# A change to a kernel

A Trainium2 kernel in Tile for eight cores. Each change is traced through the code before it is run; then its result is given, and at the end why.

## The inputs

From the reference program:

~~~python
kernel_name = 'mk_adj_preln_d1_adj_r2_febfc6'
_drawn_inputs = setup_float32
def setup_float32(seed: int=0):
    np.random.seed(seed)
    _w = jnp.asarray
    def _rec_inputs():
        import jax
        import jax.numpy as jnp
        _gk = jax.random.key(0)
        x = -0.0005207 + 1.001 * jax.random.normal(jax.random.fold_in(_gk, 1), (4096, 128), jnp.float32)
        _w = (1.0 + jnp.arange(4096, dtype=jnp.float32)) ** (-0.5)
        _w = _w / _w.mean()
        _pij = jnp.clip(0.000976562 * _w[:, None] * _w[None, :], 0.0, 1.0)
        _a = jax.random.uniform(jax.random.fold_in(_gk, 2), (4096, 4096)) < _pij
        _a = jnp.logical_or(_a, jnp.eye(4096, dtype=bool))
        _af = _a.astype(jnp.float32)
        adj = _af
        return (x, adj)
    x, adj = _rec_inputs()
    def _L0_gnn_setup():
        import jax, jax.numpy as jnp
        import numpy as np
        EPS = 1e-08
        NEG = -10000000000.0
        def _l2norm(v):
            n = jnp.sqrt(jnp.sum(v * v, axis=-1, keepdims=True))
            return v / jnp.maximum(n, EPS)
        key = jax.random.key(0)
        k1, k2, k3 = jax.random.split(key, 3)
        N, M, D = (4096, 4096, 128)
        x = jax.random.normal(k1, (N, D), dtype=jnp.float32)
        y = jax.random.normal(k2, (M, D), dtype=jnp.float32)
        adj = (jax.random.uniform(k3, (N, M)) < 0.02).astype(jnp.float32)
        adj = adj.at[jnp.arange(N), jnp.arange(N) % M].set(1.0)
        return {'x': x, 'y': y, 'adj': adj}
    _L0_gnn_all = _L0_gnn_setup()
    _L0_gnn_in = {k: v for k, v in _L0_gnn_all.items() if k in ('y',)}
    del _L0_gnn_all
    return {'x': x, 'adj': adj, 'L0_gnn_y': _L0_gnn_in['y']}
def setup_float32(seed=0):
    import zlib
    import numpy as np
    out = dict(_drawn_inputs(seed))
    spreads = {}
    factors = {}
    for name, (base, spread) in spreads.items():
        noise = np.random.default_rng([zlib.crc32(name.encode()), seed]).standard_normal(out[name].shape)
        drawn = base * np.exp(spread * noise) if base else spread * noise
        out[name] = jnp.asarray(drawn.astype(out[name].dtype))
    for name, factor in factors.items():
        out[name] = (out[name] * factor).astype(out[name].dtype)
    return out
def setup_inputs():
    return {k: jnp.asarray(v).astype(jnp.bfloat16) for k, v in setup_float32(0).items()}
~~~

## The kernel

This version passes the check below.

~~~python
import math
from concourse import mybir
from concourse.libnrt import PhysicalAddress, get_dma_mask_from_physical, logical_to_physical_core_id
from concourse.masks import make_identity
BF = mybir.dt.bfloat16
F32 = mybir.dt.float32
ALU = mybir.AluOpType
ACTF = mybir.ActivationFunctionType
N, D, R = 4096, 128, 8
Q = N // R
J = Q // 128
T = N // 128
NY = 4
TY = T // NY
LC = NY - 1
TA = 4
GROUPS = (((0, 2), (2, 2), (4, 4)), ((0, 2), (2, 2), (4, 4)))
LAST = TY
HALF = LAST // 2
STEPS = T - LAST + 2 * HALF
NA = (T - LAST) // TA
TINY = 2.0 ** -60
def input_shard_spec():
    return {
        "x": (("core_a", "core_b", "hbm"), None),
        "adj": (("core_a", "core_b", "hbm"), None),
    }
def kernel(tc, ins, outs):
    nc = tc.nc
    with (
        tc.sbuf_pool(name="const", bufs=1) as cp,
        tc.sbuf_pool(name="work", bufs=10) as wp,
        tc.psum_pool(name="ps_acc", bufs=1) as pacc,
        tc.psum_pool(name="ps_s", bufs=3) as pss,
        tc.psum_pool(name="ps_m", bufs=2) as psm,
    ):
        with tc.manual_schedule():
            body(tc, nc, ins["x"], ins["adj"], ins["L0_gnn_y"], outs[0], cp, wp, pacc, pss, psm)
def body(tc, nc, x, adj, y, out, cp, wp, pacc, pss, psm):
    x_sb = cp.tile([128, J, D], BF, name="x_sb")
    kT = [cp.tile([128, 1, TY * 128], BF, name=f"kT{c}") for c in range(LC)]
    adjT = [cp.tile([128, TA, Q], BF, name=f"adjT{c}") for c in range(NA)]
    adjH = [cp.tile([128, LAST, 256], BF, name=f"adjH{h}") for h in range(2)]
    yb = [cp.tile([128, TY, D + 1], BF, name=f"yb{c}") for c in range(NY)]
    nc.sync.dma_start(out=x_sb[:].rearrange("p (h i) d -> p h i d", h=2),
                      in_=x[:, :].rearrange("(h p i) d -> p h i d", h=2, p=128))
    def load_keys(c):
        nc.sync.dma_start_transpose(out=kT[c][:], in_=y[c * TY * 128:(c + 1) * TY * 128, :])
    def load_mask(a):
        nc.sync.dma_start_transpose(out=adjT[a][:], in_=adj[:, a * TA * 128:(a + 1) * TA * 128])
    def load_rows(g):
        k, n = LC * TY + g * h0, h0
        nc.sync.dma_start(out=yb[LC][:, g * n:g * n + n, 0:D], in_=y[k * 128:(k + n) * 128, :].rearrange("(u p) d -> p u d", p=128))
    h0 = TY // 2
    nc.vector.memset(yb[LC][:, :, D:D + 1], 2.0)
    for c in range(LC):
        load_keys(c)
    load_mask(0)
    load_mask(1)
    load_rows(0)
    load_mask(2)
    load_rows(1)
    for a in range(3, NA):
        load_mask(a)
    for h in range(2):
        nc.sync.dma_start_transpose(out=adjH[h][:], in_=adj[h * 256:h * 256 + 256, NA * TA * 128:])
    nc.scalar.preload_act_table_set("natural_log_exp_and_others")
    zeros = cp.tile([128, Q], BF, name="zeros")
    nc.vector.memset(zeros[:], 0.0)
    every = [[cp.tile([128, n, 2, D], BF, name=f"every{h}{k}") for k, (_, n) in enumerate(GROUPS[h])] for h in range(2)]
    mine = [e[0][:, 0] for e in every]
    for e in every[0]:
        nc.vector.memset(e[:], 0.0)
    ident = cp.tile([128, 128], BF, name="ident")
    make_identity(nc, ident[:])
    ones = cp.tile([128, 1], BF, name="ones")
    nc.gpsimd.memset(ones[:], 1.0)
    mean_w = cp.tile([128, 128], BF, name="mean_w")
    nc.gpsimd.memset(mean_w[:], TINY / N)
    fall = cp.tile([128, D + 1], BF, name="fall")
    nc.gpsimd.memset(fall[:, D:D + 1], 2.0 * TINY)
    ln_half = cp.tile([128, 1], F32, name="ln_half")
    nc.gpsimd.memset(ln_half[:], -math.log(2.0))
    half = cp.tile([128, TY], F32, name="half")
    nc.gpsimd.memset(half[:], -0.5)
    for c in range(LC):
        nc.gpsimd.memset(yb[c][:, :, D:D + 1], 2.0)
    for e in every[1]:
        nc.gpsimd.memset(e[:], 0.0)
    st = cp.tile([128, J, 6], F32, name="st")
    mv = cp.tile([128, J, 2], F32, name="mv")
    veps = cp.tile([128, J], F32, name="veps")
    vs = cp.tile([128, J], F32, name="vs")
    ss = cp.tile([128, J], F32, name="ss")
    lnq = cp.tile([128, J], F32, name="lnq")
    rq = cp.tile([128, J], F32, name="rq")
    rstd = cp.tile([128, J], F32, name="rstd")
    cc = cp.tile([128, J, D], BF, name="cc")
    cs = cp.tile([128, J, D], BF, name="cs")
    qn = cp.tile([128, J, D], BF, name="qn")
    qT = cp.tile([128, 2, 128, 2], BF, name="qT")
    sq = [cp.tile([128, TY * 128], BF, name=f"sq{c}") for c in range(LC)]
    kn = cp.tile([128, TY, D], BF, name="kn")
    knT = cp.tile([128, TY, 128], BF, name="knT")
    ssn = cp.tile([128, TY], F32, name="ssn")
    lnk = cp.tile([128, 2 * TY], F32, name="lnk")
    sqn = cp.tile([128, TY, D], BF, name="sqn")
    misc = pacc.tile([128, 512], F32, name="misc")
    ssk, ymb = misc[:, 0:T], misc[:, 128:128 + D]
    kn_ps = misc[:, 256:512].bitcast(BF).rearrange("p (u k) -> p u k", k=128)
    ssm = cp.tile([128, T], F32, name="ssm")
    rk = cp.tile([128, T], F32, name="rk")
    banks = [pacc.tile([128, 512], F32, name=f"acc{h}") for h in range(2)]
    accA, accB = (b[:, 0:2 * (D + 1)].rearrange("p (i d) -> p i d", i=2) for b in banks)
    acc = [accA[:, 0], accA[:, 1], accB[:, 0], accB[:, 1]]
    base = cp.tile([128, J, D], F32, name="base")
    ysum = cp.tile([128, TA, D], F32, name="ysum")
    ysv = cp.tile([128, TA, D], BF, name="ysv")
    ysumb = cp.tile([128, D], BF, name="ysumb")
    z = cp.tile([128, J], F32, name="z")
    zd = cp.tile([128, J, 128], BF, name="zd")
    r = cp.tile([128, J], F32, name="r")
    yps, ss_, es, ps_ = {}, {}, {}, {}
    done, ahead, exped = 0, 3, 0
    def warm(n):
        w = pss.tile([128, Q], F32, name="s_ps", tag="s")
        for _ in range(n):
            nc.tensor.matmul(w[:], zeros[:, 0:128], zeros[:], start=True, stop=True)
    def square(c, eng, lo=0, hi=TY):
        s = slice(lo * 128, hi * 128)
        eng.tensor_mul(sq[c][:, s], kT[c][:, 0, s], kT[c][:, 0, s])
    def key_sums(c, lo=0, hi=TY):
        for u in range(lo, hi):
            t = c * TY + u
            nc.tensor.matmul(ssk[:, t:t + 1], sq[c][:, u * 128:(u + 1) * 128], ones[:], start=True, stop=True)
    def key_floor(c, lo=0, hi=TY):
        s = slice(c * TY + lo, c * TY + hi)
        nc.vector.tensor_scalar(ssm[:, s], ssn[:, lo:hi] if c == LC else ssk[:, s], 1e-16, None, ALU.max)
    def key_norms(c, lo=0, hi=TY):
        s = slice(c * TY + lo, c * TY + hi)
        key_floor(c, lo, hi)
        nc.gpsimd.tensor_tensor(rk[:, s], ssm[:, s], half[:, 0:hi - lo], ALU.pow)
    def late_norms(lo, hi):
        nonlocal exped
        nc.scalar.activation(lnk[:, 0:hi - lo], ssm[:, lo:hi], ACTF.Ln)
        exped += 1
        exps(exped)
        nc.scalar.activation(rk[:, lo:hi], lnk[:, 0:hi - lo], ACTF.Exp, scale=-0.5)
    def y_transpose(c, lo=0, hi=TY):
        if lo == 0 and c < 2:
            yps[c] = psm.tile([128, TY, 128], BF, name="yps", tag="m")
        elif lo == 0:
            yps[c] = banks[c - 2][:].bitcast(BF).rearrange("p (u d) -> p u d", u=TY)
        for u in range(lo, hi):
            nc.tensor.transpose(yps[c][:, u, :], kT[c][:, 0, u * 128:(u + 1) * 128], ident[:])
    def y_evac(c, lo=0, hi=TY):
        nc.vector.tensor_copy(yb[c][:, lo:hi, 0:D], yps[c][:, lo:hi, :])
    def y_half(c, i):
        return yb[c][:, i * TA:(i + 1) * TA, 0:D]
    def sum_y(c, i):
        nc.gpsimd.tensor_add(ysum[:], ysum[:], y_half(c, i))
    def row_sums(u):
        v = yb[LC][:, u, 0:D]
        nc.vector.scalar_tensor_tensor(sqn[:, u], v, 1.0, v, ALU.mult, ALU.mult, accum_out=ssn[:, u:u + 1])
    def scale_rows(g):
        u = slice(g * h0, g * h0 + h0)
        nc.gpsimd.tensor_mul(kn[:, u], yb[LC][:, u, 0:D], rk[:, LC * TY:][:, u].unsqueeze(2).broadcast_to([128, h0, D]))
    def row_transpose(g):
        for u in range(h0):
            nc.tensor.transpose(kn_ps[:, u], kn[:, g * h0 + u, :], ident[:])
    def row_evac(g):
        nc.vector.tensor_copy(knT[:, g * h0:g * h0 + h0], kn_ps)
    warm(8)
    square(0, nc.gpsimd, 0, h0)
    def query_norm(h):
        c = slice(2 * h, 2 * h + 2)
        nc.vector.tensor_max(ss[:, c], ss[:, c], vs[:, c])
        nc.scalar.activation(lnq[:, c], ss[:, c], ACTF.Ln, scale=65536.0)
    def query_scale(h):
        c = slice(2 * h, 2 * h + 2)
        nc.scalar.activation(rq[:, c], lnq[:, c], ACTF.Exp, scale=-0.5)
    for h in range(2):
        for j in (2 * h, 2 * h + 1):
            nc.vector.bn_stats(st[:, j, :], x_sb[:, j, :])
        for j in (2 * h, 2 * h + 1):
            nc.vector.bn_aggr(mv[:, j, :], st[:, j, :])
        for j in (2 * h, 2 * h + 1):
            nc.vector.tensor_scalar(cc[:, j, :], x_sb[:, j, :], mv[:, j, 0:1], 0.0, ALU.subtract, ALU.max)
            if j == 2:
                query_norm(0)
            if j < 3:
                nc.scalar.activation(cs[:, j, :], cc[:, j, :], ACTF.Square, accum_out=ss[:, j:j + 1])
        nc.vector.tensor_scalar(vs[:, 2 * h:2 * h + 2], mv[:, 2 * h:2 * h + 2, 1], 1e-5, 1e-16, ALU.add, ALU.mult)
    query_scale(0)
    nc.vector.scalar_tensor_tensor(cs[:, 3, :], cc[:, 3, :], 1.0, cc[:, 3, :], ALU.mult, ALU.mult, accum_out=ss[:, 3:4])
    y_transpose(0, 0, 6)
    key_sums(0, 0, h0)
    query_norm(1)
    query_scale(1)
    y_transpose(0, 6, TY)
    qps = [pss.tile([128, 2 * J, 128], BF, name="qps", tag="s") for _ in range(2)]
    y_transpose(1)
    nc.vector.tensor_scalar(qn[:, 0, :], cc[:, 0, :], rq[:, 0:1], None, ALU.mult)
    key_norms(0, 0, h0)
    for j in range(1, J):
        nc.vector.tensor_scalar(qn[:, j, :], cc[:, j, :], rq[:, j:j + 1], None, ALU.mult)
        if j == 1:
            nc.vector.tensor_scalar_add(veps[:], mv[:, :, 1], 1e-5)
    for j in range(J):
        nc.tensor.transpose(qps[j // 2][:, j % 2, :], qn[:, j, :], ident[:])
    square(0, nc.vector, h0, TY)
    nc.scalar.activation(qT[:, 0].rearrange("d p i -> d i p"), qps[0][:, 0:2], ACTF.Copy, scale=256.0)
    nc.vector.tensor_scalar(qT[:, 1], qps[1][:, 0:2].rearrange("d i p -> d p i"), 256.0, None, ALU.mult)
    square(1, nc.gpsimd, 0, h0)
    nc.scalar.activation(rstd[:], veps[:], ACTF.Ln)
    nc.scalar.activation(rstd[:], rstd[:], ACTF.Exp, scale=-0.5, bias=ln_half[:])
    qTf = qT[:].rearrange("d h p i -> d (h p i)")
    def unit(t):
        v = t - (T - LAST)
        return v // HALF, T - LAST + 2 * (v % HALF)
    def scores(t):
        pool, tag = (psm, "m") if t >= 4 and (t - 4) % 5 in (0, 4) else (pss, "s")
        s_ps = pool.tile([128, Q], F32, name="s_ps", tag=tag)
        if t < T - LAST:
            u = t % TY
            nc.tensor.matmul(s_ps[:], kT[t // TY][:, 0, u * 128:(u + 1) * 128], qTf, start=True, stop=True)
        else:
            h, k = unit(t)
            for m in range(2):
                nc.tensor.matmul(s_ps[:, m * 256:m * 256 + 256], knT[:, k % TY + m], qTf[:, h * 256:h * 256 + 256], start=True, stop=True)
        ss_[t] = s_ps
    def exps(t):
        es[t] = wp.tile([128, Q], BF, name="e")
        ps_[t] = wp.tile([128, 2, 128, 2], BF, name="p")
        nc.scalar.activation(es[t][:], ss_[t][:], ACTF.Exp, scale=rk[:, t:t + 1] if t < T - LAST else 1.0)
    def mask(t):
        p = ps_[t][:].rearrange("k m p i -> k m (p i)")
        if t < T - LAST:
            a = adjT[t // TA][:, t % TA].rearrange("k (m q) -> k m q", m=2)
        else:
            h, k = unit(t)
            a = adjH[h][:, k - T + LAST:k - T + LAST + 2]
        nc.vector.tensor_mul(p, es[t][:].rearrange("k (m q) -> k m q", m=2), a)
    def pv(t):
        for m in range(2):
            h, k = (m, t) if t < T - LAST else unit(t)
            if t >= T - LAST:
                k += m
            for i in range(2):
                nc.tensor.matmul(acc[2 * h + i], ps_[t][:, m, :, i], yb[k // TY][:, k % TY, :],
                                 start=(t == 0 and i == 0), stop=(k == T - 1), skip_group_check=True)
    def residual(j):
        nc.vector.scalar_tensor_tensor(base[:, j, :], cc[:, j, :], rstd[:, j:j + 1], x_sb[:, j, :], ALU.mult, ALU.add)
    def empty_rows():
        for h, a in enumerate((accA, accB)):
            nc.vector.tensor_scalar(z[:, 2 * h:2 * h + 2], a[:, :, D], 1e-6, None, ALU.is_lt)
    def finish(j):
        nc.vector.scalar_tensor_tensor(mine[j // 2][:, j % 2], acc[j][:, 0:D], r[:, j:j + 1], base[:, j, :], ALU.mult, ALU.add)
    es[0] = wp.tile([128, Q], BF, name="e")
    ps_[0] = wp.tile([128, 2, 128, 2], BF, name="p")
    s0 = [pss.tile([128, Q], F32, name="s_ps", tag="s") for _ in range(2)]
    for h in range(2):
        nc.tensor.matmul(s0[h][:, 0:256], kT[0][:, 0, 0:128], qTf[:, h * 256:h * 256 + 256], start=True, stop=True)
        nc.scalar.activation(es[0][:, h * 256:h * 256 + 256], s0[h][:, 0:256], ACTF.Exp, scale=rk[:, 0:1])
        if not h:
            key_sums(0, h0, TY)
            y_transpose(2)
    scores(1)
    scores(2)
    scores(3)
    y_evac(0)
    key_norms(0, h0, TY)
    y_evac(2)
    square(2, nc.gpsimd, 0, h0)
    def lead(t):
        nonlocal ahead, exped
        while ahead < min(STEPS - 1, t + (4 if t < 4 or 24 < t < 27 else 5 if t < 25 else 3)):
            ahead += 1
            scores(ahead)
        while exped < min(STEPS - 1, t + 1):
            exped += 1
            exps(exped)
    for t in range(STEPS - HALF):
        lead(t)
        mask(t)
        if t == 0:
            square(1, nc.vector, h0, TY)
        if t in (1, 2):
            y_evac(1, (t - 1) * h0, t * h0)
        for u in {5: (0,), 6: (1,), 7: (2,), 8: (3,), 9: (4,), 10: (5, 6), 11: (7,)}.get(t, ()):
            row_sums(u)
        if t == 8:
            key_floor(2)
            key_floor(LC, 0, h0)
            sum_y(1, 0)
        if t == 10:
            late_norms(2 * TY, LC * TY + h0)
            scale_rows(0)
            sum_y(1, 1)
        if t == 12:
            key_floor(LC, h0, TY)
        if t == 14:
            late_norms(LC * TY + h0, T)
            scale_rows(1)
            sum_y(LC, 1)
        if t in (14, 18):
            row_transpose((t - 14) // 4)
        if t in (15, 19):
            row_evac((t - 15) // 4)
        if t == 14:
            nc.vector.tensor_add(ysv[:], y_half(2, 0), y_half(2, 1))
        if t == 17:
            nc.vector.tensor_add(ysv[:], ysv[:], y_half(LC, 0))
        if t == 18:
            nc.gpsimd.tensor_add(ysum[:], ysum[:], ysv[:])
            nc.gpsimd.tensor_add(ysum[:, 0:2], ysum[:, 0:2], ysum[:, 2:4])
            nc.gpsimd.tensor_add(ysumb[:], ysum[:, 0], ysum[:, 1])
            nc.gpsimd.tensor_mul(zd[:], ident[:].unsqueeze(1).broadcast_to([128, J, 128]), z[:].unsqueeze(2).broadcast_to([128, J, 128]))
        while done < t - (1 if t < 4 or t > 19 else 2) + 1:
            pv(done)
            done += 1
            if done == 15:
                empty_rows()
        if t == 1:
            key_sums(1)
            key_norms(1)
            square(2, nc.gpsimd, h0, TY)
            nc.gpsimd.tensor_add(ysum[:], y_half(0, 0), y_half(0, 1))
        if t == 7:
            key_sums(2)
        if 20 <= t < 20 + J:
            residual(t - 20)
        if t == 23:
            nc.tensor.matmul(ymb, mean_w[:], ysumb[:], start=True, stop=True)
        if t == 25:
            nc.vector.tensor_copy(fall[:, 0:D], ymb)
    def fallback(j):
        nc.tensor.matmul(acc[j], zd[:, j, :], fall[:], start=False, stop=False, skip_group_check=True)
    o = out[:, :].rearrange("(r h p i) d -> h p r i d", p=128, h=2, i=2)
    with tc.collective(replica_groups=[list(range(R))], shared_outs=[e[:, int(not k):] for ev in every for k, e in enumerate(ev)], sems=sum(map(len, GROUPS)),
                       alternate_barrier_sems=True) as cc_:
        fallback(0)
        fallback(1)
        pv(STEPS - HALF - 1)
        for t in range(STEPS - HALF, STEPS):
            lead(t)
            mask(t)
            if t == STEPS - HALF:
                fallback(2)
                fallback(3)
            if t == STEPS - HALF + 1:
                nc.vector.reciprocal(r[:, 0:2], accA[:, :, D])
                finish(0)
            if t == STEPS - 1:
                finish(1)
            pv(t)
        nc.vector.reciprocal(r[:, 2:4], accB[:, :, D])
        finish(2)
        finish(3)
        for arm in tc.SwitchCoreId([mybir.EngineType.Pool, mybir.EngineType.SP], n=256):
            rank = arm.logical % R
            chip = [logical_to_physical_core_id(arm.logical - rank + i, arm.node_id_4, trn_type="TRN2") for i in range(R)]
            masks = [get_dma_mask_from_physical(p, chip[0]) for p in chip]
            sems = iter(cc_.sems)
            pieces = [(every[h][k], *g, next(sems)) for h in range(2) for k, g in enumerate(GROUPS[h])]
            if rank:
                to = PhysicalAddress.from_phys(chip[0])
                for h in range(2):
                    for e, first, n, sem in pieces[h * len(GROUPS[0]):][:len(GROUPS[h])]:
                        if first <= rank < first + n:
                            for i in range(2):
                                cc_.remote_dma(e[:, rank - first, i], mine[h][:, i], remote_sem=sem, pid=to.pnc, routing_id=to.rid,
                                               dma_engine_mask=masks[rank])
            else:
                cc_.wait_entry_barrier(synchronizes=[e[:, int(not first):] for e, first, *_ in pieces])
                for e, first, n, sem in pieces:
                    lo = int(not first)
                    cc_.wait_inc(sem, 2 * sum(m.bit_count() for m in masks[first + lo:first + n]), acquire=[e[:, lo:]])
                for h in range(2):
                    for e, first, n, sem in pieces[h * len(GROUPS[0]):][:len(GROUPS[h])]:
                        nc.sync.dma_start(out=o[h][:, first:first + n], in_=e[:])
~~~

## The check

Each version is built for the chip and then run in the instruction-level simulator with its race detector on. The run must end, and the outputs must be finite and agree with the reference within bounds. A version can fail by a data race, a semaphore race, a deadlock, NaN or inf, wrong values, a read of memory that it has not written, or a refusal by the build. The simulator fills memory that was never written with NaN and refuses most reads of bytes that still belong to an earlier tile. Tile gives a tile its slot at its first write; tiles of one tag take their slots in the order in which the code first writes them, while other ready work may be reordered; a deadlock over slots is found when the kernel is built.

## Change 1, to the kernel above

~~~diff
--- before.py
+++ after.py
@@ -57,10 +57,11 @@
         load_keys(c)
     load_mask(0)
     load_mask(1)
+    load_mask(2)
     load_rows(0)
-    load_mask(2)
+    load_mask(3)
     load_rows(1)
-    for a in range(3, NA):
+    for a in range(4, NA):
         load_mask(a)
     for h in range(2):
         nc.sync.dma_start_transpose(out=adjH[h][:], in_=adj[h * 256:h * 256 + 256, NA * TA * 128:])
@@ -287,29 +288,30 @@
             square(1, nc.vector, h0, TY)
         if t in (1, 2):
             y_evac(1, (t - 1) * h0, t * h0)
-        for u in {5: (0,), 6: (1,), 7: (2,), 8: (3,), 9: (4,), 10: (5, 6), 11: (7,)}.get(t, ()):
+        for u in {10: (0,), 11: (1,), 12: (2,), 13: (3,), 15: (4,), 16: (5, 6), 17: (7,)}.get(t, ()):
             row_sums(u)
         if t == 8:
             key_floor(2)
-            key_floor(LC, 0, h0)
             sum_y(1, 0)
         if t == 10:
-            late_norms(2 * TY, LC * TY + h0)
+            late_norms(2 * TY, LC * TY)
+        if t == 13:
+            key_norms(LC, 0, h0)
             scale_rows(0)
             sum_y(1, 1)
-        if t == 12:
+        if t == 17:
             key_floor(LC, h0, TY)
-        if t == 14:
+        if t == 18:
             late_norms(LC * TY + h0, T)
             scale_rows(1)
             sum_y(LC, 1)
-        if t in (14, 18):
-            row_transpose((t - 14) // 4)
-        if t in (15, 19):
-            row_evac((t - 15) // 4)
+        if t in (17, 21):
+            row_transpose((t - 17) // 4)
+        if t in (18, 22):
+            row_evac((t - 18) // 4)
         if t == 14:
             nc.vector.tensor_add(ysv[:], y_half(2, 0), y_half(2, 1))
-        if t == 17:
+        if t == 16:
             nc.vector.tensor_add(ysv[:], ysv[:], y_half(LC, 0))
         if t == 18:
             nc.gpsimd.tensor_add(ysum[:], ysum[:], ysv[:])
@@ -328,8 +330,8 @@
             nc.gpsimd.tensor_add(ysum[:], y_half(0, 0), y_half(0, 1))
         if t == 7:
             key_sums(2)
-        if 20 <= t < 20 + J:
-            residual(t - 20)
+        if 4 <= t < 4 + J:
+            residual(t - 4)
         if t == 23:
             nc.tensor.matmul(ymb, mean_w[:], ysumb[:], start=True, stop=True)
         if t == 25:
~~~

### Trace

1. The hunks, in order.
 - Loads: `load_mask(2)` goes ahead of `load_rows(0)`, `load_mask(3)` ahead of `load_rows(1)`, and the rest become `range(4, NA)`. Touches `adjT[2]`, `adjT[3]`, `yb[3]`.
 - `row_sums`: from t = 5..11 to t = 10..13 and 15..17. Touches `sqn`, `ssn`.
 - t == 8 loses `key_floor(LC, 0, h0)`. t == 10 becomes `late_norms(2 * TY, LC * TY)`. t == 13 gains `key_norms(LC, 0, h0)`, and takes `scale_rows(0)` and `sum_y(1, 1)`. Touches `ssm`, `rk`, `lnk`, `kn`, `ysum`.
 - `key_floor(LC, h0, TY)`: 12 to 17. `late_norms(LC * TY + h0, T)`, `scale_rows(1)`, `sum_y(LC, 1)`: 14 to 18.
 - `row_transpose`: (14, 18) to (17, 21). `row_evac`: (15, 19) to (18, 22). Touches `kn_ps` in the `misc` bank, and `knT`.
 - The second `ysv` add: 17 to 16.
 - `residual`: t = 20..23 to t = 4..7. Touches `base`.

2. Constants: T = 32, TY = 8, LC = 3, TA = 4, LAST = 8, HALF = 4, STEPS = 24 + 8 = 32, NA = (32 - 8) / 4 = 6, h0 = 4. The main loop is `range(STEPS - HALF)`, t = 0..27.

3. Loads. Are all six masks still loaded once? Order: 0, 1, 2, rows 0, 3, rows 1, then 4 and 5. Each `adjT[a]` is written once, and both halves of `yb[3]` are written. The DMAs come before every consumer in the code, so Tile has a writer to wait for on each. The transposes all leave from SP, one stream, so the Trainium skill's warning about two transposing streams does not apply. Closed by `for a in range(4, NA)`.

4. Norms of the third chunk. `key_sums(2)` at t = 7 writes `ssk` 16..23; `key_floor(2)` at t = 8 writes `ssm` 16..23; `late_norms(16, 24)` at t = 10 writes `rk` 16..23 through `lnk[:, 0:8]`, whose width is 16. The first reader is `exps(16)`. The extra `exps` inside `late_norms` makes `exped` 12 at t = 10; `lead(10)` raised `ahead` to 15, so `ss_[12]` exists. `exps(16)` comes at t = 15. In order.

5. Norms of row group 0. At t = 13 the order is `row_sums(3)`, then `key_norms(LC, 0, h0)`. Sums 0, 1, 2, 3 are at t = 10, 11, 12, 13, so `ssn[:, 0:4]` is complete. `key_floor` picks `ssn` since `c == LC`; the pow writes `rk` 24..27 on GpSimd with SBUF operands `ssm` and `half[:, 0:4]`, all F32, with shapes 4, 4, 4. `scale_rows(0)` follows and reads `rk[:, 24:28]`. No PSUM operand reaches GpSimd here. Closed.

6. Norms of row group 1. Sums 4, 5, 6, 7 are at t = 15, 16, 16, 17; `key_floor(LC, 4, 8)` at t = 17 comes after `row_sums(7)` in the same body. `late_norms(28, 32)` at t = 18 writes `rk` 28..31; its `exps` takes `exped` from 19 to 20, and `ahead` is 23 then. `scale_rows(1)` at t = 18 writes `kn[:, 4:8]`. In order so far.

7. Transposes and `knT`. `row_transpose(0)` at t = 17 reads `kn[:, 0:4]`, written from t = 13. `row_evac(0)` at t = 18 is `(18 - 18) // 4 = 0` and writes `knT[:, 0:4]`. `row_transpose(1)` at t = 21 reads `kn[:, 4:8]`, and `row_evac(1)` at t = 22 writes `knT[:, 4:8]`. Nothing else writes `knT`.

8. When does `scores` first read each half of `knT`? It reads `knT[:, k % TY + m]` for t >= 24, with k from `unit(t)`:
 - unit(24): v = 0, h = 0, k = 24, blocks 0 and 1.
 - unit(25): k = 26, blocks 2 and 3.
 - unit(26): v = 2, h = 0, k = 24 + 4 = 28, blocks 4 and 5.
 - unit(27): k = 30, blocks 6 and 7.

 `lead(t)` runs first in each trip and, for 4 <= t < 25, issues scores up to t + 5. `lead(19)` issues `scores(24)`, `lead(20)` issues `scores(25)`, `lead(21)` issues `scores(26)`, and `lead(22)` issues `scores(27)`.

9. Compare. Blocks 0..3 are written at t = 18 and read at t = 19 and 20: in order. Blocks 4 and 5 are read by `scores(26)` in `lead(21)`, but their only writer, `row_evac(1)`, stands in trip 22, after `lead(22)`. Blocks 6 and 7 are read by `scores(27)` in `lead(22)`, ahead of `row_evac(1)` later in that same trip. Could Tile move the write ahead of the read? It follows the traced order: a read then a write of the same bytes is a write-after-read edge, which holds the write back. With the old timing, `row_evac(1)` stood in trip 19, two trips before `lead(21)`. The new timing is three trips later and the look-ahead of 5 did not move.

10. What do those bytes hold? `knT` is one tile of the `bufs=1` pool `const`, already given its slot by the t = 18 write. Bytes of blocks 4..7 have no writer before the read, so they are never-written memory, filled with NaN. The moving operand `qTf` is finite, yet the stationary operand is NaN; `scores(26)` and `scores(27)` would carry NaN into `es`, and on into `acc`. The root event is the unwritten read.

11. Remaining places, briefly. `kn_ps` in `misc`: transposes at t = 17 and 21, evacuations at 18 and 22, `ymb` at t = 23 in other columns; a bf16 transpose clears the bank's has_written bits by the Trainium skill's PSUM page, but the `ssk` and `ymb` matmuls are single with `start=True`, so no open sum is lost. `ysv`: 14, then 16, then read at 18; `yb[3][:, 0:4]` is loaded by `load_rows(0)`. `sum_y(LC, 1)` at t = 18 precedes the final `ysum` adds in the same body. `zd` at t = 18 reads `z`, written by `empty_rows()` at t = 16, when `done` reaches 15.

12. `residual(0..3)` at t = 4..7 reads `cc`, `rstd` and `x_sb`, all written before the loop, and writes `base`, read only by `finish`. Closed by the `rstd` activations that precede `qTf`.

13. Forecast. One fault, certain on every schedule: `scores(26)`, issued by `lead(21)`, multiplies `knT[:, 4]` and `knT[:, 5]`, which only `row_evac(1)` in trip 22 writes. The other moves keep writer before reader. The run is expected to fail first as a read of memory that was never written; NaN downstream is its consequence.

Verdict before the run: it reads memory that it has not written, or goes out of bounds (chance of passing: 3 in 100).

### Result

The version read memory that it had not written, or went out of bounds.

~~~text
concourse.bass_interp.WorkerFailure: Worker process crashed during simulation: 1 (exit code 1), 2 (exit code 1), 3 (exit code 1), 4 (exit code 1), 5 (exit code 1), 6 (exit code 1), 7 (exit code 1), 8 (exit code 1)
Worker 1 raised RuntimeError: Attempt to read data for sbuf tensor knT_191 (id: 51) accessed memory that's uninitialized
(The other workers' errors are in this exception's `raised`, and on stderr.)
~~~

## Trying a fix

Step 9 found it: the message's `knT_191` is `knT`, whose blocks 4 and 5 `scores(26)` reads in `lead(21)`, before `row_evac(1)` in trip 22. Both second-group stages must fit between `scale_rows(1)` at t = 18 and `lead(21)`; 19 and 20 do.

~~~diff
--- before.py
+++ after.py
@@ -306,8 +306,8 @@
             scale_rows(1)
             sum_y(LC, 1)
-        if t in (17, 21):
-            row_transpose((t - 17) // 4)
-        if t in (18, 22):
-            row_evac((t - 18) // 4)
+        if t in (17, 19):
+            row_transpose((t - 17) // 2)
+        if t in (18, 20):
+            row_evac((t - 18) // 2)
         if t == 14:
             nc.vector.tensor_add(ysv[:], y_half(2, 0), y_half(2, 1))
~~~

The divisors of 2 give groups 0 and 1. Group 1 is scaled at 18, transposed at 19 and copied at 20, so `scores(26)` and `scores(27)` in trips 21 and 22 have their writer. `row_evac(0)` at 18 empties `kn_ps` before the transpose at 19 reuses it, and `lead(20)` reads only blocks 2 and 3. No tile is added. What remains is a second fault hidden in the other moves; their orders recount cleanly. Chance of passing: 92 in 100.

The patched version passed the check.

The run confirms that writing `knT` blocks 4 to 7 in trip 20 closes the unwritten read; the patched version was not run on a chip. The patch cures the fault: `scores(26)` and `scores(27)` now wait for the copy whose result they read. It gives up part of the delay of group 1: `row_transpose(1)` now stands one trip after `scale_rows(1)`, not three. A reach of 3 in `lead` from trip 21 on would also place `scores(26)` and `scores(27)` after `row_evac(1)` in trip 22, but this was not run. The change's other hunks were not tested singly.

## Why change 1 failed

The rule is in the check, which fails a read of unwritten memory: in this kernel a tile's bytes must be written in traced order before a matmul reads them. Before the change `if t in (15, 19):` protected these lines, since it put the only writer of blocks 4 to 7 ahead of every look-ahead that reads them.

A chip would be harmed (not run): the matmul would take stale SBUF bytes as keys for the first query half, and nothing in the code orders the write first.

The trace in hindsight. Steps 8 and 9 decided it, and they hold; step 9 named the late writer, and step 10 drew from it that the bytes are unwritten at the read. The message settles that the checker stops at the unwritten read before any NaN is reported. The trace named no second fault, and the run of the patched version showed none. The moved loads, `residual` and the `ysv` add also stand in the patched version, which passed.

To carry over. When a producer is moved to a later trip of a loop that issues its consumers several trips ahead, compute the trip in which the look-ahead issues the first read of each part of the buffer, and check that the write is traced before it.
